# A change to a kernel

A Trainium2 kernel in Tile for eight cores. Each change is traced through the code before it is run; then its result is given, and at the end why.

## The inputs

From the reference program:

~~~python
kernel_name = 'mk_adj_ffn_d1_adj_512_6ccd2b'
~~~

The reference program's inputs, by name, type and shape, before any split over the cores:

~~~text
x: bfloat16 [3327, 512]
adj: bfloat16 [3327, 3327]
L0_gnn_w: bfloat16 [512, 512]
L0_ffn_gw1: bfloat16 [512, 256]
L0_ffn_gb1: bfloat16 [256]
L0_ffn_gw2: bfloat16 [256, 8]
L0_ffn_gb2: bfloat16 [8]
L0_ffn_we1: bfloat16 [8, 512, 1024]
L0_ffn_be1: bfloat16 [8, 1024]
L0_ffn_we2: bfloat16 [8, 1024, 512]
L0_ffn_be2: bfloat16 [8, 512]
~~~

## The kernel

This version passes the check below.

~~~python
import concourse.bass as bass
import concourse.tile as tile
from concourse import mybir
BF = mybir.dt.bfloat16
F32 = mybir.dt.float32
U32 = mybir.dt.uint32
I32 = mybir.dt.int32
AF = mybir.ActivationFunctionType
OP = mybir.AluOpType
AX = mybir.AxisListType
N = 3327
D = 512
T = 416
P4 = 104
NC26 = 26
E = 8
H = 1024
NS = 208
G8 = [list(range(8))]
def input_shard_spec():
    return {}
def kernel(tc, ins, outs):
    nc = tc.nc
    x, adj, gw = ins["x"], ins["adj"], ins["L0_gnn_w"]
    gw1, gb1, gw2, gb2 = (ins["L0_ffn_" + n] for n in ("gw1", "gb1", "gw2", "gb2"))
    we1, be1, we2, be2 = (ins["L0_ffn_" + n] for n in ("we1", "be1", "we2", "be2"))
    out = outs[0]
    pid = nc.partition_id()
    base = nc.snap(pid * T - pid // 7, min_val=0, max_val=N - T)
    from contextlib import ExitStack
    ET = mybir.EngineType
    with ExitStack() as st:
        st.enter_context(tc.manual_schedule(engines={ET.SP, ET.PE}))
        cst = st.enter_context(tc.sbuf_pool(name="cst", bufs=1))
        wpool = st.enter_context(tc.sbuf_pool(name="wpool", bufs=1))
        keep = st.enter_context(tc.sbuf_pool(name="keep", bufs=1))
        dram = st.enter_context(tc.tile_pool(name="dram", bufs=1, space=bass.MemoryType.DRAM))
        ident = cst.tile([128, 128], BF, name="ident")
        nc.vector.memset(ident[:], 1.0)
        nc.gpsimd.affine_select(out=ident[:], in_=ident[:], pattern=[[-1, 128]], base=0,
                                channel_multiplier=1, compare_op=OP.is_equal, fill=0.0)
        ones = cst.tile([128, 128], BF, name="ones")
        nc.vector.memset(ones[:], 1.0)
        tri = cst.tile([128, 128], BF, name="tri")
        nc.vector.memset(tri[:], 1.0)
        nc.gpsimd.affine_select(out=tri[:], in_=tri[:], pattern=[[1, 128]], base=0,
                                channel_multiplier=-1, compare_op=OP.is_gt, fill=0.0)
        iotas = cst.tile([128, NS], BF, name="iotas")
        nc.gpsimd.iota(iotas[:], pattern=[[1, NS]], base=0, channel_multiplier=0,
                       allow_small_or_imprecise_dtypes=True)
        nhalf = cst.tile([128, 4], F32, name="nhalf")
        nc.vector.memset(nhalf[:], -0.5)
        iota8 = cst.tile([P4, 4, 8], F32, name="iota8")
        nc.gpsimd.iota(iota8[:], pattern=[[0, 4], [1, 8]], base=0, channel_multiplier=0,
                       allow_small_or_imprecise_dtypes=True)
        ph = ExitStack()
        pa = ph.enter_context(tc.sbuf_pool(name="pa", bufs=1))
        ab = ph.enter_context(tc.sbuf_pool(name="ab", bufs=2))
        A = [None] * 4
        adjv = adj[bass.ds(base, T), :].rearrange("(p k) c -> p k c", k=4)
        xo = keep.tile([P4, 4, D], BF, name="xo")
        nc.scalar.dma_start(out=xo[:], in_=x[bass.ds(base, T), :].rearrange("(p k) c -> p k c", k=4))
        for k in range(4):
            A[k] = ab.tile([P4, N + 1], BF, name="A")
            nc.vector.memset(A[k][:, N:N + 1], 0.0)
            nc.sync.dma_start(out=A[k][:, 0:N], in_=adjv[:, k, :])
        xt = pa.tile([128, NC26, D], BF, name="xt")
        nc.vector.memset(xt[96:128, 25, :], 0.0)
        xv = x[0:127 * 26, :].rearrange("(p c) d -> p c d", c=26)
        for (c0, c1) in ((0, 6), (6, 13), (13, 20), (20, 26)):
            nc.sync.dma_start(out=xt[0:127, c0:c1, :], in_=xv[:, c0:c1, :])
        nc.scalar.dma_start(out=xt[127:128, 0:25, :],
                            in_=x[127 * 26:N, :].rearrange("(p c) d -> p c d", p=1))
        wg = keep.tile([128, 4, D], BF, name="wg")
        nc.sync.dma_start(out=wg[:], in_=gw[:, :].rearrange("(c p) n -> p c n", p=128))
        g1 = keep.tile([128, 4, 256], BF, name="g1")
        nc.sync.dma_start(out=g1[:], in_=gw1[:, :].rearrange("(c p) n -> p c n", p=128))
        g2 = keep.tile([128, 2, 8], BF, name="g2")
        nc.scalar.dma_start(out=g2[:], in_=gw2[:, :].rearrange("(c p) n -> p c n", p=128))
        b2row = keep.tile([1, 8], BF, name="b2row")
        nc.scalar.dma_start(out=b2row[:], in_=gb2[:].rearrange("(o n) -> o n", o=1))
        be2s = keep.tile([8, D], BF, name="be2s")
        nc.scalar.dma_start(out=be2s[:], in_=be2[:, :])
        brow = keep.tile([66, 128], BF, name="brow")
        nc.scalar.dma_start(out=brow[0:64, :], in_=be1[:, :].rearrange("e (c p) -> (e c) p", p=128))
        nc.scalar.dma_start(out=brow[64:66, :], in_=gb1[:].rearrange("(c p) -> c p", p=128))
        W1, W2 = [], []
        for e in range(E):
            w1 = wpool.tile([128, 4, H], BF, name=f"w1_{e}")
            nc.sync.dma_start(out=w1[:], in_=we1[e, :, :].rearrange("(c p) n -> p c n", p=128))
            w2 = wpool.tile([128, 8, D], BF, name=f"w2_{e}")
            nc.sync.dma_start(out=w2[:], in_=we2[e, :, :].rearrange("(c p) n -> p c n", p=128))
            W1.append(w1)
            W2.append(w2)
        AT = pa.tile([128, NC26, 4, P4], BF, name="AT")
        ps1 = ph.enter_context(tc.psum_pool(name="ps1", bufs=2))
        psd = ph.enter_context(tc.psum_pool(name="psd", bufs=1))
        sm = ph.enter_context(tc.sbuf_pool(name="sm", bufs=1))
        mv = sm.tile([P4, 4, 2], F32, name="mv")
        for k in range(4):
            bs = sm.tile([P4, 6], F32, name=f"bs{k}")
            nc.vector.bn_stats(out=bs[:], in_=xo[:, k, :])
            nc.vector.bn_aggr(out=mv[:, k, :], in_=bs[:])
        rv = sm.tile([P4, 4], F32, name="rv")
        nc.vector.tensor_scalar(out=rv[:], in0=mv[:, :, 1], scalar1=1e-5, scalar2=None, op0=OP.add)
        nc.gpsimd.tensor_tensor(out=rv[:], in0=rv[:], in1=nhalf[0:P4, :], op=OP.pow)
        deg = psd.tile([P4, 4], F32, name="deg")
        GR = [(0, 9), (9, 18), (18, 26)]
        i = 0
        for k in range(4):
            Av = A[k][:].rearrange("p (q c) -> p q c", c=26)
            for (c0, c1) in GR:
                pt = ps1.tile([128, 9, P4], BF, name="pt")
                for c in range(c0, c1):
                    nc.tensor.transpose(pt[:, c - c0, :], Av[:, :, c], ident[0:P4, 0:P4])
                if i % 2 == 0:
                    nc.vector.tensor_copy(AT[:, c0:c1, k, :], pt[:, 0:c1 - c0, :])
                else:
                    nc.scalar.copy(AT[:, c0:c1, k, :], pt[:, 0:c1 - c0, :])
                i += 1
                for c in range(c0, c1):
                    nc.tensor.matmul(deg[:, k:k + 1], lhsT=AT[:, c, k, :], rhs=ones[:, 0:1],
                                     start=(c == 0), stop=(c == 25))
        bT = keep.tile([128, 66], F32, name="bT")
        pb = psd.tile([128, 66], BF, name="pb")
        nc.tensor.transpose(pb[:], brow[:], ident[0:66, 0:66])
        nc.vector.tensor_copy(bT[:], pb[:])
        dv = keep.tile([P4, 4], F32, name="dv")
        nc.vector.tensor_scalar(out=dv[:], in0=deg[:], scalar1=1.0, scalar2=None, op0=OP.add)
        nc.gpsimd.tensor_tensor(out=dv[:], in0=dv[:], in1=nhalf[0:P4, :], op=OP.pow)
        so = sm.tile([P4, 4, 2], F32, name="so")
        nc.vector.tensor_tensor(out=so[:, :, 0], in0=dv[:], in1=rv[:], op=OP.mult)
        nc.vector.scalar_tensor_tensor(out=so[:, :, 1], in0=mv[:, :, 0], scalar=-1.0, in1=so[:, :, 0],
                                       op0=OP.mult, op1=OP.mult)
        loc = dram.tile([P4, 8], F32, name="loc")
        gat = dram.tile([8 * P4 + 2, 8], F32, name="gat")
        nc.sync.dma_start(out=loc[:], in_=so[:].rearrange("p a b -> p (a b)"))
        with tc.collective(replica_groups=G8, shared_outs=[gat[0:8 * P4, :]], sems=1) as cc:
            (recv,) = cc.sems
            inc = cc.remote_dma_broadcast_einops(gat[0:8 * P4, :], loc[:], remote_sem=recv,
                                                 repeat="R p f -> S (R p) f")
            cc.wait_inc(recv, inc, acquire=[gat[0:8 * P4, :]])
        stj = sm.tile([128, NC26, 2], F32, name="stj")
        gf = gat[:].rearrange("a b -> (a b)")
        nc.vector.memset(stj[96:128, 25, :], 0.0)
        nc.sync.dma_start(out=stj[0:112, :, :], in_=gf[0:112 * 52].rearrange("(p c two) -> p c two", c=26, two=2))
        nc.sync.dma_start(out=stj[112:127, :, :],
                          in_=gf[112 * 52 + 2:127 * 52 + 2].rearrange("(p c two) -> p c two", c=26, two=2))
        nc.sync.dma_start(out=stj[127:128, 0:25, :],
                          in_=gf[127 * 52 + 2:127 * 52 + 52].rearrange("(p c two) -> p c two", p=1, two=2))
        xso = ab.tile([P4, 4, D], BF, name="xso", tag="A")
        for k in range(4):
            nc.vector.tensor_scalar(out=xso[:, k, :], in0=xo[:, k, :], scalar1=so[:, k, 0:1],
                                    scalar2=so[:, k, 1:2], op0=OP.mult, op1=OP.add)
        for c in range(NC26):
            if c % 3 == 2:
                nc.scalar.activation(out=xt[:, c, :], in_=xt[:, c, :], func=AF.Identity,
                                     bias=stj[:, c, 1:2], scale=stj[:, c, 0:1])
            else:
                nc.vector.tensor_scalar(out=xt[:, c, :], in0=xt[:, c, :], scalar1=stj[:, c, 0:1],
                                        scalar2=stj[:, c, 1:2], op0=OP.mult, op1=OP.add)
        psm = ph.enter_context(tc.psum_pool(name="psm", bufs=1))
        mp = [psm.tile([128, T], F32, name=f"mp{dc}") for dc in range(4)]
        for c in range(NC26):
            for dc in range(4):
                nc.tensor.matmul(mp[dc][:], lhsT=xt[:, c, dc * 128:(dc + 1) * 128],
                                 rhs=AT[:, c, :, :].rearrange("p a b -> p (a b)"),
                                 start=(c == 0), stop=(c == NC26 - 1))
            if c == 0:
                for dc in range(4):
                    for k in range(4):
                        nc.tensor.matmul(mp[dc][:, k * P4:(k + 1) * P4],
                                         lhsT=xso[:, k, dc * 128:(dc + 1) * 128],
                                         rhs=ident[0:P4, 0:P4], start=False, stop=False,
                                         skip_group_check=True)
        mT = keep.tile([128, 4, T], BF, name="mT")
        for dc in range(4):
            if dc % 2 == 0:
                nc.vector.tensor_copy(mT[:, dc, :], mp[dc][:])
            else:
                nc.scalar.copy(mT[:, dc, :], mp[dc][:])
        ph.close()
        pk = st.enter_context(tc.sbuf_pool(name="pk", bufs=1))
        ph = ExitStack()
        tmp = ph.enter_context(tc.sbuf_pool(name="tmp", bufs=2))
        pb_ = ph.enter_context(tc.sbuf_pool(name="pb", bufs=1))
        ps2 = ph.enter_context(tc.psum_pool(name="ps2", bufs=2))
        ps3 = ph.enter_context(tc.psum_pool(name="ps3", bufs=1))
        x1 = pk.tile([P4, 4, D], F32, name="x1")
        hks = pk.tile([128, 4, 4 * NS + P4], BF, name="hks")
        CT = pk.tile([P4, 4, 2, P4], BF, name="CT")
        hk = pb_.tile([P4, 4, D], BF, name="hk")
        hT = pb_.tile([128, 4, T], BF, name="hT")
        for k in range(4):
            pz = ps2.tile([P4, D], F32, name="pz")
            for dc in range(4):
                nc.tensor.matmul(pz[:], lhsT=mT[:, dc, k * P4:(k + 1) * P4], rhs=wg[:, dc, :],
                                 start=(dc == 0), stop=(dc == 3))
            rl = tmp.tile([P4, D], F32, name="rl")
            nc.scalar.activation(out=rl[:], in_=pz[:], func=AF.Relu, scale=dv[:, k:k + 1])
            ex = tmp.tile([P4, D], F32, name="ex")
            nc.vector.tensor_scalar(out=ex[:], in0=pz[:], scalar1=dv[:, k:k + 1], scalar2=0.0,
                                    op0=OP.mult, op1=OP.min)
            nc.scalar.activation(out=ex[:], in_=ex[:], func=AF.Exp)
            nc.vector.scalar_tensor_tensor(out=ex[:], in0=ex[:], scalar=-1.0, in1=xo[:, k, :],
                                           op0=OP.add, op1=OP.add)
            nc.vector.tensor_tensor(out=x1[:, k, :], in0=ex[:], in1=rl[:], op=OP.add)
            bs = tmp.tile([P4, 6], F32, name="bs2")
            mvk = tmp.tile([P4, 2], F32, name="mvk")
            nc.vector.bn_stats(out=bs[:], in_=x1[:, k, :])
            nc.vector.bn_aggr(out=mvk[:], in_=bs[:])
            r2 = tmp.tile([P4, 1], F32, name="r2")
            nc.vector.tensor_scalar(out=r2[:], in0=mvk[:, 1:2], scalar1=1e-5, scalar2=None, op0=OP.add)
            nc.gpsimd.tensor_tensor(out=r2[:], in0=r2[:], in1=nhalf[0:P4, 0:1], op=OP.pow)
            nc.vector.tensor_scalar(out=hk[:, k, :], in0=x1[:, k, :], scalar1=mvk[:, 0:1], scalar2=r2[:, 0:1],
                                    op0=OP.subtract, op1=OP.mult)
            ph_t = ps2.tile([128, 4, P4], BF, name="ph_t")
            for dc in range(4):
                nc.tensor.transpose(ph_t[:, dc, :], hk[:, k, dc * 128:(dc + 1) * 128], ident[0:P4, 0:P4])
            nc.scalar.copy(hT[:, :, k * P4:(k + 1) * P4], ph_t[:])
        gT1 = pb_.tile([128, 2, T], BF, name="gT1")
        for hc in range(2):
            pg = ps2.tile([128, T], F32, name="pg", tag="pz")
            for dc in range(4):
                nc.tensor.matmul(pg[:], lhsT=g1[:, dc, hc * 128:(hc + 1) * 128], rhs=hT[:, dc, :],
                                 start=(dc == 0), stop=(dc == 3))
            nc.scalar.activation(out=gT1[:, hc, :], in_=pg[:], func=AF.Relu, bias=bT[:, 64 + hc:65 + hc])
        lg = ps3.tile([P4, 4, 8], F32, name="lg")
        for k in range(4):
            for hc in range(2):
                nc.tensor.matmul(lg[:, k, :], lhsT=gT1[:, hc, k * P4:(k + 1) * P4], rhs=g2[:, hc, :],
                                 start=(hc == 0), stop=False)
            nc.tensor.matmul(lg[:, k, :], lhsT=ones[0:1, 0:P4], rhs=b2row[:], start=False, stop=True)
        l = pb_.tile([P4, 4, 8], F32, name="l")
        nc.vector.tensor_copy(l[:], lg[:])
        mx = pb_.tile([P4, 4, 8], F32, name="mx")
        mi = pb_.tile([P4, 4, 8], U32, name="mi")
        for k in range(4):
            nc.vector.max(out=mx[:, k, :], in_=l[:, k, :])
            nc.vector.max_index(out=mi[:, k, :], in_max=mx[:, k, :], in_values=l[:, k, :])
        mif = pb_.tile([P4, 4, 2], F32, name="mif")
        nc.vector.tensor_copy(mif[:], mi[:, :, 0:2])
        bc = [mif[:, :, j:j + 1].broadcast_to([P4, 4, 8]) for j in range(2)]
        mm = pb_.tile([P4, 2, 4, 8], BF, name="mm")
        for j in range(2):
            nc.vector.tensor_tensor(out=mm[:, j], in0=iota8[:], in1=bc[j], op=OP.is_equal)
        MM = pb_.tile([P4, 4, 8], BF, name="MM")
        nc.vector.tensor_tensor(out=MM[:], in0=mm[:, 0], in1=mm[:, 1], op=OP.add)
        gt = pb_.tile([P4, 2, 4, 8], BF, name="gt")
        for j in range(2):
            nc.vector.tensor_tensor(out=gt[:, j], in0=iota8[:], in1=bc[j], op=OP.is_gt)
        cat = pb_.tile([P4, 8, 8], BF, name="cat")
        catv = cat[:, 1:7, :].rearrange("p (g three) e -> p g three e", three=3)[:, :, 0:2, :]
        nc.vector.tensor_tensor(out=catv, in0=gt[:, 0].rearrange("p (g two) e -> p g two e", two=2),
                                in1=gt[:, 1].rearrange("p (g two) e -> p g two e", two=2), op=OP.add)
        nc.vector.tensor_copy(cat[:, 3, :], MM[:, 0, :])
        nc.vector.tensor_tensor(out=cat[:, 6, :], in0=MM[:, 0, :], in1=MM[:, 1, :], op=OP.add)
        nc.vector.tensor_tensor(out=cat[:, 7, :], in0=cat[:, 6, :], in1=MM[:, 2, :], op=OP.add)
        nc.vector.tensor_tensor(out=cat[:, 0, :], in0=cat[:, 7, :], in1=MM[:, 3, :], op=OP.add)
        prow = ps3.tile([1, 64], F32, name="prow")
        nc.tensor.matmul(prow[:], lhsT=ones[0:P4, 0:1], rhs=cat[:].rearrange("p a b -> p (a b)"),
                         start=True, stop=True)
        row = pk.tile([1, 64], I32, name="row")
        nc.vector.tensor_scalar(out=row[:, 0:8], in0=prow[:, 0:8], scalar1=1.0, scalar2=None, op0=OP.max)
        nc.vector.tensor_copy(row[:, 8:64], prow[:, 8:64])
        slot = ps3.tile([P4, 4, 8], F32, name="slot")
        nc.tensor.matmul(slot[:].rearrange("p a b -> p (a b)"), lhsT=tri[0:P4, 0:P4],
                         rhs=MM[:].rearrange("p a b -> p (a b)"), start=True, stop=False)
        nc.tensor.matmul(slot[:].rearrange("p (g t) e -> p g (t e)", t=2), lhsT=ones[0:P4, 0:P4],
                         rhs=catv.rearrange("p g t e -> p g (t e)"), start=False, stop=True)
        sl = pb_.tile([P4, 2, 4, 8], F32, name="sl")
        for j in range(2):
            nc.vector.tensor_tensor(out=sl[:, j], in0=mm[:, j], in1=slot[:], op=OP.mult)
        s12 = pb_.tile([P4, 2, 4], F32, name="s12")
        nc.vector.tensor_reduce(out=s12[:], in_=sl[:], axis=AX.X, op=OP.add)
        Gk = pb_.tile([P4, 4, NS], BF, name="Gk")
        for k in range(4):
            nc.vector.tensor_scalar(out=Gk[:, k, :], in0=iotas[0:P4, :], scalar1=s12[:, 0, k:k + 1], scalar2=None,
                                    op0=OP.is_equal)
            nc.vector.scalar_tensor_tensor(out=Gk[:, k, :], in0=iotas[0:P4, :], scalar=s12[:, 1, k:k + 1],
                                           in1=Gk[:, k, :], op0=OP.is_equal, op1=OP.add)
        for k in range(4):
            for g in range(2):
                pgk = ps2.tile([128, 2, NS], F32, name="pgk", tag="ph_t")
                for i in range(2):
                    dc = 2 * g + i
                    nc.tensor.matmul(pgk[:, i, :], lhsT=hk[:, k, dc * 128:(dc + 1) * 128], rhs=Gk[:, k, :],
                                     start=True, stop=True)
                if g == 0:
                    nc.scalar.copy(hks[:, 0:2, k * NS:(k + 1) * NS], pgk[:])
                else:
                    nc.vector.tensor_copy(hks[:, 2:4, k * NS:(k + 1) * NS], pgk[:])
        nc.vector.memset(hks[:, :, 4 * NS:4 * NS + P4], 0.0)
        ex8 = pb_.tile([P4, 4, 8], F32, name="ex8")
        nc.vector.tensor_tensor(out=ex8[:], in0=mx[:], in1=mx[:, :, 0:1].broadcast_to([P4, 4, 8]), op=OP.subtract)
        nc.scalar.activation(out=ex8[:], in_=ex8[:], func=AF.Exp)
        ssum = pb_.tile([P4, 4], F32, name="ssum")
        nc.vector.tensor_reduce(out=ssum[:], in_=ex8[:], axis=AX.X, op=OP.add)
        nc.vector.reciprocal(out=ssum[:], in_=ssum[:])
        dp = pb_.tile([P4, 4], F32, name="dp")
        nc.vector.scalar_tensor_tensor(out=dp[:], in0=ex8[:, :, 1], scalar=-1.0, in1=ssum[:], op0=OP.add, op1=OP.mult)
        nc.scalar.activation(out=dp[:], in_=dp[:], func=AF.Exp)
        wv = pb_.tile([P4, 2, 4], F32, name="wv")
        den = pb_.tile([P4, 4], F32, name="den")
        nc.vector.tensor_scalar(out=den[:], in0=dp[:], scalar1=1.0, scalar2=None, op0=OP.add)
        nc.vector.reciprocal(out=wv[:, 0, :], in_=den[:])
        nc.vector.tensor_tensor(out=wv[:, 1, :], in0=wv[:, 0, :], in1=dp[:], op=OP.mult)
        Ck = pb_.tile([P4, 4, NS], BF, name="Ck")
        C2 = pb_.tile([P4, NS], BF, name="C2")
        for k in range(4):
            nc.gpsimd.tensor_scalar(out=Ck[:, k, :], in0=iotas[0:P4, :], scalar1=s12[:, 0, k:k + 1],
                                    scalar2=wv[:, 0, k:k + 1], op0=OP.is_equal, op1=OP.mult)
            nc.gpsimd.tensor_scalar(out=C2[:], in0=iotas[0:P4, :], scalar1=s12[:, 1, k:k + 1],
                                    scalar2=wv[:, 1, k:k + 1], op0=OP.is_equal, op1=OP.mult)
            nc.gpsimd.tensor_tensor(out=Ck[:, k, :], in0=Ck[:, k, :], in1=C2[:], op=OP.add)
        pct = ps3.tile([P4, 4, 2, P4], BF, name="pct")
        for k in range(4):
            for s in range(2):
                nc.tensor.transpose(pct[:, k, s, :], Ck[:, k, s * P4:(s + 1) * P4], ident[0:P4, 0:P4])
        nc.vector.tensor_copy(CT[:], pct[:])
        cm = pb_.tile([P4, 2, 4, 8], F32, name="cm")
        for j in range(2):
            nc.gpsimd.tensor_tensor(out=cm[:, j], in0=mm[:, j],
                                    in1=wv[:, j, :].rearrange("p (k o) -> p k o", o=1).broadcast_to([P4, 4, 8]), op=OP.mult)
        cbf = pb_.tile([P4, 4, 8], BF, name="cbf")
        nc.gpsimd.tensor_tensor(out=cbf[:], in0=cm[:, 0], in1=cm[:, 1], op=OP.add)
        cT = pb_.tile([8, 4, P4], BF, name="cT")
        pc = ps3.tile([8, 4, P4], BF, name="pc", tag="lg")
        for k in range(4):
            nc.tensor.transpose(pc[:, k, :], cbf[:, k, :], ident[0:P4, 0:P4])
        nc.vector.tensor_copy(cT[:], pc[:])
        for k in range(4):
            pe = ps2.tile([P4, D], F32, name="pe", tag="pz")
            nc.tensor.matmul(pe[:], lhsT=cT[:, k, :], rhs=be2s[:], start=True, stop=True)
            nc.vector.tensor_tensor(out=x1[:, k, :], in0=x1[:, k, :], in1=pe[:], op=OP.add)
        ph.close()
        ET = mybir.EngineType
        _, pen = nc.values_load_multi_w_load_instructions(row[:, 0:8], engines=[ET.PE], min_val=1, max_val=T,
                                                          skip_runtime_bounds_check_because="counts of 416 tokens, floored at 1")
        _, acv = nc.values_load_multi_w_load_instructions(row[:, 0:32], engines=[ET.Activation], min_val=0, max_val=T,
                                                          skip_runtime_bounds_check_because="counts of 416 tokens")
        _, dvv = nc.values_load_multi_w_load_instructions(row[:, 32:64], engines=[ET.DVE], min_val=0, max_val=T,
                                                          skip_runtime_bounds_check_because="counts of 416 tokens")
        for e in range(E):
            nc.tensor.move_shape([nc.tensor.shape_register(e)], [[(1, pen[e])]])
            nc.scalar.move_shape([nc.scalar.shape_register(e)], [[(1, acv[e])]])
        def lim(v, m):
            if isinstance(v, int):
                return v
            return nc.s_assert_within(v, 0, m, skip_runtime_bounds_check_because="a k group has 104 tokens, 208 slots")
        def off_(k, e):
            return {0: acv[8 + e], 1: acv[16 + e], 2: dvv[e], 3: dvv[8 + e]}[k]
        def pos_(k, e):
            return {0: 0, 1: acv[24 + e], 2: dvv[16 + e], 3: dvv[24 + e]}[k]
        offs = {(k, e): lim(off_(k, e), NS) for k in range(4) for e in range(E)}
        poss = {(k, e): lim(pos_(k, e), P4 * k) for k in range(4) for e in range(E)}
        def off(k, e):
            return offs[k, e]
        def pos(k, e):
            return poss[k, e]
        def cp(k, o, i):
            if k < 2:
                nc.scalar.copy(o, i)
            else:
                nc.vector.tensor_copy(o, i)
        ph = ExitStack()
        pcs = ph.enter_context(tc.sbuf_pool(name="pcs", bufs=2))
        pc4 = ph.enter_context(tc.sbuf_pool(name="pc4", bufs=4))
        pc1 = ph.enter_context(tc.sbuf_pool(name="pc1", bufs=1))
        psf = ph.enter_context(tc.psum_pool(name="psf", bufs=4))
        psy = ph.enter_context(tc.psum_pool(name="psy", bufs=1))
        py = psy.tile([128, 4, 512], F32, name="py")
        nc.vector.memset(py[:], 0.0)
        yk = [pc1.tile([128, 4, NS + P4], BF, name=f"yk{k}") for k in range(4)]
        hTe = [None] * E
        gTs = [None] * E
        def gather(e):
            hTe[e] = pc4.tile([128, 4, T], BF, name="hTe")
            for k in range(4):
                cp(k, hTe[e][:, :, bass.ds(pos(k, e), P4)],
                   hks[:, :, k * NS:k * NS + NS + P4][:, :, bass.ds(off(k, e), P4)])
        def F(e):
            gTs[e] = pcs.tile([128, 8, T], BF, name="gT")
            for hc in range(8):
                pf = psf.tile([128, T], F32, name="pf")
                for dc in range(4):
                    nc.tensor.matmul(pf[:].shape_from_register(nc.tensor.shape_register(e)),
                                     lhsT=W1[e][:, dc, hc * 128:(hc + 1) * 128],
                                     rhs=hTe[e][:, dc, :].shape_from_register(nc.tensor.shape_register(e)),
                                     start=(dc == 0), stop=(dc == 3))
                nc.scalar.activation(out=gTs[e][:, hc, :].shape_from_register(nc.scalar.shape_register(e)),
                                     in_=pf[:].shape_from_register(nc.scalar.shape_register(e)),
                                     func=AF.Gelu, bias=bT[:, e * 8 + hc:e * 8 + hc + 1])
        def S(e):
            for dc in range(4):
                for hc in range(8):
                    nc.tensor.matmul(py[:, dc, 0:T].shape_from_register(nc.tensor.shape_register(e)),
                                     lhsT=W2[e][:, hc, dc * 128:(dc + 1) * 128],
                                     rhs=gTs[e][:, hc, :].shape_from_register(nc.tensor.shape_register(e)),
                                     start=(hc == 0), stop=(hc == 7))
            for k in range(4):
                cp(k, yk[k][:, :, bass.ds(off(k, e), P4)], py[:, :, bass.ds(pos(k, e), P4)])
        gather(0)
        gather(1)
        F(0)
        for e in range(E):
            if e + 2 < E:
                gather(e + 2)
            if e + 1 < E:
                F(e + 1)
            S(e)
        ob = pk.tile([P4, 4, D], BF, name="ob")
        for k in range(4):
            pt2 = psf.tile([P4, 2, D], BF, name="pt2", tag="pf")
            for s in range(2):
                for dc in range(4):
                    nc.tensor.transpose(pt2[:, s, dc * 128:(dc + 1) * 128], yk[k][:, dc, s * P4:(s + 1) * P4],
                                        ident[:])
            yr = pcs.tile([P4, 2, D], BF, name="yr")
            nc.scalar.copy(yr[:], pt2[:])
            po = psf.tile([P4, D], F32, name="po", tag="pf")
            for s in range(2):
                nc.tensor.matmul(po[:], lhsT=CT[:, k, s, :], rhs=yr[:, s, :], start=(s == 0), stop=(s == 1))
            nc.vector.tensor_tensor(out=ob[:, k, :], in0=po[:], in1=x1[:, k, :], op=OP.add)
        ph.close()
        fin = st.enter_context(tc.sbuf_pool(name="fin", bufs=1))
        allo = fin.tile([P4, 8, 4 * D], BF, name="allo")
        with tc.collective(replica_groups=G8, shared_outs=[allo[:]], sems=1) as cc:
            (recv,) = cc.sems
            inc = cc.remote_dma_broadcast_einops(allo[:], ob[:].rearrange("p k d -> p (k d)"), remote_sem=recv,
                                                 repeat="R p f -> S p R f")
            cc.wait_inc(recv, inc, acquire=[allo[:]])
        for r in range(8):
            b0 = r * T - (r // 7)
            eng = nc.sync if r % 2 == 0 else nc.scalar
            eng.dma_start(out=out[b0:b0 + T, :].rearrange("(p k) d -> p (k d)", k=4), in_=allo[:, r, :])
~~~

## The check

Each version is built for the chip and then run in the instruction-level simulator with its race detector on. The run must end, and the outputs must be finite and agree with the reference within bounds. A version can fail by a data race, a semaphore race, a deadlock, NaN or inf, wrong values, a read of memory that it has not written, or a refusal by the build. The simulator fills memory that was never written with NaN and refuses most reads of bytes that still belong to an earlier tile. Tile gives a tile its slot at its first write; tiles of one tag take their slots in the order in which the code first writes them, while other ready work may be reordered; a deadlock over slots is found when the kernel is built.

## Change 1, to the kernel above

~~~diff
--- before.py
+++ after.py
@@ -53,6 +53,29 @@
         iota8 = cst.tile([P4, 4, 8], F32, name="iota8")
         nc.gpsimd.iota(iota8[:], pattern=[[0, 4], [1, 8]], base=0, channel_multiplier=0,
                        allow_small_or_imprecise_dtypes=True)
+        sh = nc.snap(pid // 7, min_val=0, max_val=1)
+        sel = cst.tile([128, 2], F32, name="sel")
+        nc.gpsimd.iota(sel[:], pattern=[[1, 2]], base=0, channel_multiplier=0, allow_small_or_imprecise_dtypes=True)
+        shv = cst.tile([128, 1], F32, name="shv")
+        nc.vector.tensor_copy(shv[:], sel[:, bass.ds(sh, 1)])
+        tt = cst.tile([P4, 4], F32, name="tt")
+        nc.gpsimd.iota(tt[:], pattern=[[1, 4]], base=0, channel_multiplier=4, allow_small_or_imprecise_dtypes=True)
+        nc.vector.tensor_scalar(out=tt[:], in0=tt[:], scalar1=shv[0:P4, 0:1], scalar2=None, op0=OP.subtract)
+        i17 = cst.tile([P4, 17], F32, name="i17")
+        nc.gpsimd.iota(i17[:], pattern=[[26, 17]], base=0, channel_multiplier=0, allow_small_or_imprecise_dtypes=True)
+        i26 = cst.tile([P4, 26], F32, name="i26")
+        nc.gpsimd.iota(i26[:], pattern=[[1, 26]], base=0, channel_multiplier=0, allow_small_or_imprecise_dtypes=True)
+        ge = cst.tile([P4, 4, 17], F32, name="ge")
+        Lq = cst.tile([P4, 4, 16], F32, name="Lq")
+        qv = cst.tile([P4, 4], F32, name="qv")
+        Rc = cst.tile([P4, 4, 26], F32, name="Rc")
+        for k in range(4):
+            nc.vector.tensor_scalar(out=ge[:, k, :], in0=i17[:], scalar1=tt[:, k:k + 1], scalar2=None, op0=OP.is_le)
+        nc.vector.tensor_tensor(out=Lq[:], in0=ge[:, :, 0:16], in1=ge[:, :, 1:17], op=OP.subtract)
+        nc.vector.tensor_reduce(out=qv[:], in_=ge[:, :, 1:17], axis=AX.X, op=OP.add)
+        nc.vector.scalar_tensor_tensor(out=qv[:], in0=qv[:], scalar=-26.0, in1=tt[:], op0=OP.mult, op1=OP.add)
+        for k in range(4):
+            nc.vector.tensor_scalar(out=Rc[:, k, :], in0=i26[:], scalar1=qv[:, k:k + 1], scalar2=None, op0=OP.is_equal)
         ph = ExitStack()
         pa = ph.enter_context(tc.sbuf_pool(name="pa", bufs=1))
         ab = ph.enter_context(tc.sbuf_pool(name="ab", bufs=2))
@@ -84,14 +107,6 @@
         brow = keep.tile([66, 128], BF, name="brow")
         nc.scalar.dma_start(out=brow[0:64, :], in_=be1[:, :].rearrange("e (c p) -> (e c) p", p=128))
         nc.scalar.dma_start(out=brow[64:66, :], in_=gb1[:].rearrange("(c p) -> c p", p=128))
-        W1, W2 = [], []
-        for e in range(E):
-            w1 = wpool.tile([128, 4, H], BF, name=f"w1_{e}")
-            nc.sync.dma_start(out=w1[:], in_=we1[e, :, :].rearrange("(c p) n -> p c n", p=128))
-            w2 = wpool.tile([128, 8, D], BF, name=f"w2_{e}")
-            nc.sync.dma_start(out=w2[:], in_=we2[e, :, :].rearrange("(c p) n -> p c n", p=128))
-            W1.append(w1)
-            W2.append(w2)
         AT = pa.tile([128, NC26, 4, P4], BF, name="AT")
         ps1 = ph.enter_context(tc.psum_pool(name="ps1", bufs=2))
         psd = ph.enter_context(tc.psum_pool(name="psd", bufs=1))
@@ -132,46 +147,52 @@
         nc.vector.tensor_tensor(out=so[:, :, 0], in0=dv[:], in1=rv[:], op=OP.mult)
         nc.vector.scalar_tensor_tensor(out=so[:, :, 1], in0=mv[:, :, 0], scalar=-1.0, in1=so[:, :, 0],
                                        op0=OP.mult, op1=OP.mult)
-        loc = dram.tile([P4, 8], F32, name="loc")
-        gat = dram.tile([8 * P4 + 2, 8], F32, name="gat")
-        nc.sync.dma_start(out=loc[:], in_=so[:].rearrange("p a b -> p (a b)"))
-        with tc.collective(replica_groups=G8, shared_outs=[gat[0:8 * P4, :]], sems=1) as cc:
+        rs = sm.tile([P4, 4, 26, 2], F32, name="rs")
+        pq = psd.tile([16, 52], F32, name="pq")
+        for k in range(4):
+            nc.vector.tensor_tensor(out=rs[:, k], in0=Rc[:, k, :].rearrange("p (c o) -> p c o", o=1).broadcast_to([P4, 26, 2]),
+                                    in1=so[:, k, :].rearrange("p (o t) -> p o t", o=1).broadcast_to([P4, 26, 2]), op=OP.mult)
+        for k in range(4):
+            nc.tensor.matmul(pq[:], lhsT=Lq[:, k, :], rhs=rs[:, k].rearrange("p a b -> p (a b)"),
+                             start=(k == 0), stop=(k == 3))
+        loc = sm.tile([16, 52], F32, name="loc")
+        nc.vector.tensor_copy(loc[:], pq[:])
+        stj = sm.tile([128, NC26, 2], F32, name="stj")
+        stf = stj[:].rearrange("p a b -> p (a b)")
+        with tc.collective(replica_groups=G8, shared_outs=[stf], sems=1) as cc:
             (recv,) = cc.sems
-            inc = cc.remote_dma_broadcast_einops(gat[0:8 * P4, :], loc[:], remote_sem=recv,
-                                                 repeat="R p f -> S (R p) f")
-            cc.wait_inc(recv, inc, acquire=[gat[0:8 * P4, :]])
-        stj = sm.tile([128, NC26, 2], F32, name="stj")
-        gf = gat[:].rearrange("a b -> (a b)")
-        nc.vector.memset(stj[96:128, 25, :], 0.0)
-        nc.sync.dma_start(out=stj[0:112, :, :], in_=gf[0:112 * 52].rearrange("(p c two) -> p c two", c=26, two=2))
-        nc.sync.dma_start(out=stj[112:127, :, :],
-                          in_=gf[112 * 52 + 2:127 * 52 + 2].rearrange("(p c two) -> p c two", c=26, two=2))
-        nc.sync.dma_start(out=stj[127:128, 0:25, :],
-                          in_=gf[127 * 52 + 2:127 * 52 + 52].rearrange("(p c two) -> p c two", p=1, two=2))
+            inc = cc.remote_dma_broadcast_einops(stf, loc[:], remote_sem=recv, repeat="R q f -> S (R q) f")
+            cc.wait_inc(recv, inc, acquire=[stf])
+        W1, W2 = [], []
+        for e in range(E):
+            w1 = wpool.tile([128, 4, H], BF, name=f"w1_{e}")
+            if e == 0:
+                nc.vector.tensor_copy(w1[:, 0, 0:2], stj[:, 0, :])
+            nc.sync.dma_start(out=w1[:], in_=we1[e, :, :].rearrange("(c p) n -> p c n", p=128))
+            w2 = wpool.tile([128, 8, D], BF, name=f"w2_{e}")
+            nc.sync.dma_start(out=w2[:], in_=we2[e, :, :].rearrange("(c p) n -> p c n", p=128))
+            W1.append(w1)
+            W2.append(w2)
         xso = ab.tile([P4, 4, D], BF, name="xso", tag="A")
         for k in range(4):
             nc.vector.tensor_scalar(out=xso[:, k, :], in0=xo[:, k, :], scalar1=so[:, k, 0:1],
                                     scalar2=so[:, k, 1:2], op0=OP.mult, op1=OP.add)
         for c in range(NC26):
-            if c % 3 == 2:
-                nc.scalar.activation(out=xt[:, c, :], in_=xt[:, c, :], func=AF.Identity,
-                                     bias=stj[:, c, 1:2], scale=stj[:, c, 0:1])
-            else:
-                nc.vector.tensor_scalar(out=xt[:, c, :], in0=xt[:, c, :], scalar1=stj[:, c, 0:1],
-                                        scalar2=stj[:, c, 1:2], op0=OP.mult, op1=OP.add)
+            nc.vector.tensor_scalar(out=xt[:, c, :], in0=xt[:, c, :], scalar1=stj[:, c, 0:1],
+                                    scalar2=stj[:, c, 1:2], op0=OP.mult, op1=OP.add)
         psm = ph.enter_context(tc.psum_pool(name="psm", bufs=1))
         mp = [psm.tile([128, T], F32, name=f"mp{dc}") for dc in range(4)]
         for c in range(NC26):
             for dc in range(4):
                 nc.tensor.matmul(mp[dc][:], lhsT=xt[:, c, dc * 128:(dc + 1) * 128],
                                  rhs=AT[:, c, :, :].rearrange("p a b -> p (a b)"),
-                                 start=(c == 0), stop=(c == NC26 - 1))
-            if c == 0:
+                                 start=(c == 0), stop=False)
+            if c == NC26 - 1:
                 for dc in range(4):
                     for k in range(4):
                         nc.tensor.matmul(mp[dc][:, k * P4:(k + 1) * P4],
                                          lhsT=xso[:, k, dc * 128:(dc + 1) * 128],
-                                         rhs=ident[0:P4, 0:P4], start=False, stop=False,
+                                         rhs=ident[0:P4, 0:P4], start=False, stop=(k == 3),
                                          skip_group_check=True)
         mT = keep.tile([128, 4, T], BF, name="mT")
         for dc in range(4):
~~~

### Trace

1. The diff, hunk by hunk.
 - Constants: `sh` (snapped `pid // 7`) and new `cst` tiles `sel`, `shv`, `tt`, `i17`, `i26`, `ge`, `Lq`, `qv`, `Rc`, made with iota and vector ops.
 - The block that loads W1 and W2 leaves its place before `AT`.
 - The DRAM tiles `loc` and `gat` and the three loads of `stj` go. `rs`, a new PSUM tile `pq` in `psd`, and `loc` in `sm` arrive. The collective now writes `stj` in SBUF through `stf`.
 - The weights load after the collective, and `w1_0` gets a small vector write first.
 - All 26 normalisations of `xt` are on the vector engine.
 - The `xso` matmuls move from c = 0 to c = 25, with new stop flags.

2. Index vectors. For core r below 7, `sh` = 0 and `tt[p,k]` = 4p + k, which is 0..415. For core 7, base = 2912 - 1 = 2911, `sh` = 1 and `tt` = -1..414. `sel` holds 0, 1, so `sel[:, bass.ds(sh, 1)]` yields 0 or 1, and both positions are written by the iota.
 - tt = 0: `ge` is 1 only at index 0, `Lq` is one-hot at 0, the sum over `ge[:, :, 1:17]` is 0, `qv` = 0, and `Rc` is one-hot at 0.
 - tt = 200: multiples up to 182 pass, indices 0..7, so `Lq` is one-hot at 7; `qv` = 200 - 182 = 18.
 - tt = 415: indices 0..15 pass (390 passes, 416 does not), so q = 15 and the remainder is 25.
 - tt = -1: `ge` is all 0, `Lq` is 0, `qv` = -1, and `Rc` matches nothing. That is node 2911, which core 6 also holds as its last token, so it is rightly dropped.

3. Does the destination layout agree with `xt`? `xt` row p holds nodes 26p..26p+25, and core r supplies nodes 416r + local, which is row 16r + q. The pattern "R q f -> S (R q) f" puts core R's 16 rows at 16R..16R+15, 128 rows in all. Row 127, column 25 would need tt = 415 on core 7, whose maximum is 414, so the matmul writes 0 there. The vector op then gives 0 from the zeroed `xt` entry. The removed memset of `stj` is thus replaced by a real write, and values agree.

4. Shapes and operands of the new product. `rs[:, k]` is [104,26,2] from two broadcasts of that same shape, both in SBUF and both starting at partition 0. `Lq[:, k, :]` is [104,16] and the moving operand is [104,52], both F32, so the output is [16,52], or 208 bytes per partition, within one bank. The group opens at k = 0 and ends at k = 3 in a tile of its own. The copy to `loc` reads PSUM on the vector engine, which is legal. `loc` is then in SBUF, where a DMA can read it.

5. Space in SBUF is tight, because the sixteen weight tiles of 8192 bytes take 131072. With sizes padded to 32 bytes: `xt` 26624, `AT` 21632, tag A 2 × 6656 = 13312, old `cst` 1344, `keep` 4096 + 4096 + 2048 + 32 + 32 + 1024 + 256 + 288 + 32 + 3328 = 15232, and old `sm` 448. The sum is 209664. New `cst`: 32 + 32 + 32 + 96 + 128 + 288 + 256 + 32 + 416 = 1312. New `sm`: `rs` 832 and `loc` 224, 1056 together. The total is 212032. The Trainium skill's SBUF page leaves about 208 KiB after the descriptor scratch. It fits by about 800 bytes.

6. Space in PSUM: does `pq` have a bank? List the pools that are open together. `ps1` opens with `bufs=2`, and tag `pt` is [128, 9, 104] in BF, 1872 bytes, so one bank per slot and two banks. `psd` opens with `bufs=1` and held `deg` and `pb`, two tags, two banks. `psm = ph.enter_context(tc.psum_pool(name="psm", bufs=1))` holds mp0..mp3, each 416 × 4 = 1664 bytes, four banks. Before the change that is 2 + 2 + 4 = 8.

7. `pq = psd.tile([16, 52], F32, name="pq")` has no `tag=`, so it does not share a slot with `deg` or `pb`; it is a third tag in `psd`. A PSUM tile is padded to a bank, so its 208 bytes cost 2048. The sum becomes 2 + 3 + 4 = 9 banks, or 18432 bytes per partition. The Trainium skill's PSUM page gives 8 banks of 2 KiB, 16384 bytes.

8. Might some pool have closed before `psm` opens? All three are entered on `ph`, and the next `ph.close()` comes after the copies into `mT`. Nothing between releases `ps1` or `psd`. Might the padding be looser than one bank? The other phases are consistent with it: `ps2` has two tags × 2 = 4 and `ps3` has lg, prow, slot, pct = 4, where `pc` takes `tag="lg"` to stay at 8; the last phase has `psf` 4 and `py` 4. Each fills 8 exactly, and the sharing of tags shows the limit being worked around. The ninth bank has no home, so allocation should be refused.

9. The remaining places, briefly. The weight loads now follow the collective on SP; `nc.vector.tensor_copy(w1[:, 0, 0:2], stj[:, 0, :])` orders the first load behind `stj`, and the load overwrites those two columns. The vector copy waits only on the exchange, which needs no weight, so no cycle forms. Later loads follow on SP, which is manually ordered.

10. The `xso` matmuls at c = 25 have `start=False`, and every column of the four `mp` tiles was written at c = 0, so they add onto the partial sum. The stop flag on k = 3 alone has no effect in hardware according to the Trainium skill; how the builder views the other three quarters is not printed. The queue order on PE keeps them before the copies' dependencies.

11. Weighing. The arithmetic, the indices and the SBUF space hold. The fault is PSUM demand of nine banks in a phase that previously used all eight, certain on every schedule and met while the kernel is being built, before any run. The residual doubt is whether the allocator can fit `pq` beside a dead tile of another pool, which no printed line suggests. The forecast is a refusal by the build for lack of PSUM space.

Verdict before the run: the build refuses it (chance of passing: 8 in 100).

### Result

The version was refused by the build.

~~~text
ValueError: Not enough space for pool "psm" with 8 kb per partition, max_allocated=0 in MemoryType.PSUM. There was 3 banks left
Pool allocated at kernel.py:203
~~~

## Trying a fix

Step 7 found it: `pq` is a third one-bank tag in `psd`, so 2 + 3 banks leave the message's 3, while `psm` asks for 8 kb, four banks. `pq` must share a slot; `deg` is last read for `dv`, on which `pq`'s operands depend.

~~~diff
--- before.py
+++ after.py
@@ -149,5 +149,5 @@
                                        op0=OP.mult, op1=OP.mult)
         rs = sm.tile([P4, 4, 26, 2], F32, name="rs")
-        pq = psd.tile([16, 52], F32, name="pq")
+        pq = psd.tile([16, 52], F32, name="pq", tag="deg")
         for k in range(4):
             nc.vector.tensor_tensor(out=rs[:, k], in0=Rc[:, k, :].rearrange("p (c o) -> p c o", o=1).broadcast_to([P4, 26, 2]),
~~~

With `tag="deg"` the pools need 2 + 2 + 4 = 8 banks. The first write of `pq` waits for the read of `deg` into `dv`, which its own operand `rs` already needs, so no cycle forms. SBUF stays at 212032 bytes in the first phase and about 211360 in the expert phase. What remains open is whether the push into `stj` and the stop flag on one quarter of each `mp` tile are accepted. Chance of passing: 77 in 100.

The patched version stopped with an error in the simulator.

~~~text
concourse.bass_interp.WorkerFailure: Worker process crashed during simulation: 1 (exit code 1), 2 (exit code 1), 3 (exit code 1), 4 (exit code 1), 5 (exit code 1), 6 (exit code 1), 7 (exit code 1), 8 (exit code 1)
Worker 1 raised RuntimeError: Attempt to read from psum tensor mp0_600 but that data is in the middle of an accumulation group.
(The other workers' errors are in this exception's `raised`, and on stderr.)
~~~

### A second try, on top of the first

The run shows that the first fault is gone: the build passes and another fault, which it hid, now shows. The message names `mp0_600`, a tile of `mp`, read inside an open accumulation group; its reader is the copy into `mT`. Change 1 gave the full-width matmuls `stop=False` for every c. Only the `xso` matmul of k = 3 carries a stop, on columns 312 to 415 of 416 and with `skip_group_check=True`, and the run shows that it left the group open. The kernel above closed each group with one matmul over all 416 columns. The repair can supply such a last matmul. Issuing the `xso` products after c = 24 and stopping at c = 25 does so; a stop on every k would rest on how matmuls with `skip_group_check=True` close parts.

~~~diff
--- before.py
+++ after.py
@@ -187,11 +187,11 @@
                 nc.tensor.matmul(mp[dc][:], lhsT=xt[:, c, dc * 128:(dc + 1) * 128],
                                  rhs=AT[:, c, :, :].rearrange("p a b -> p (a b)"),
-                                 start=(c == 0), stop=False)
-            if c == NC26 - 1:
+                                 start=(c == 0), stop=(c == NC26 - 1))
+            if c == NC26 - 2:
                 for dc in range(4):
                     for k in range(4):
                         nc.tensor.matmul(mp[dc][:, k * P4:(k + 1) * P4],
                                          lhsT=xso[:, k, dc * 128:(dc + 1) * 128],
-                                         rhs=ident[0:P4, 0:P4], start=False, stop=(k == 3),
+                                         rhs=ident[0:P4, 0:P4], start=False, stop=False,
                                          skip_group_check=True)
         mT = keep.tile([128, 4, T], BF, name="mT")
~~~

The full-width matmul at c = 25 ends each of the four groups after the sixteen `xso` products, the same form as in the passing kernel, only later in the sum. The sum has the same terms, and no bank or byte is added. The run had already reached the read of `mp0_600`, past the first collective. What is left is a race report or a wrong value further on, of which the code shows no sign. Chance of passing: 88 in 100.

The patched version passed the check.

The run confirms the closing full-width matmul together with `tag="deg"`; the patched version was not run on a chip. The shared tag cures the want of a bank; the closing matmul meets a rule of the simulator alone, and gives up only the `xso` products' place at the very end. "on which `pq`'s operands depend" is true of `rs` but not of `Lq`. The slot of `pb` is another place to mend the want of a bank.

## Why change 1 failed

A PSUM tile is padded to a whole bank and each new tag in a pool takes its own slots, while the Trainium skill's PSUM page gives 8 banks per partition. Before the change the open pools filled them exactly, with no bank to spare.

The second fault has its own rule, shown by the run: the simulator refuses a read of PSUM data that is in an accumulation group that no stop has ended. The change had removed the stop from the matmul that spanned the tile. The same skill page says that the last-matmul flag has no observable effect on hardware, so this second rule belongs to the check.

On a chip. The build refuses this version, so no program exists and nothing reaches a chip.

The trace in hindsight. Step 7 decided the refusal, with the pool list of step 6 and the lifetime check of step 8. The result settles the doubt in step 11 whether `pq` could be fitted elsewhere: it was not. Step 5's SBUF total recounts to 212032, about 800 bytes below the limit of about 208 KiB, and the patched version keeps the same SBUF tiles. Step 10 left open how the other three quarters of each `mp` tile are viewed. The first try answers that: with the shared tag and the old stop flags the build passed, and the simulator stopped at the read of `mp0_600`. So the change carried two faults, and the refusal hid the second, which step 10 had left as an open point and step 11 did not weigh.

To carry over. When a change adds a PSUM tile under a new tag (its own name where no tag is given) to a pool that is open together with others, recount the banks of all open pools at a minimum of one whole bank per tag and buffer, however few bytes the tile holds. When it moves stop flags, check, for the simulator, that the accumulation group of all data read later is ended before the read; here a full-width matmul without `skip_group_check=True` ends it.
